# A change to a kernel

A Trainium2 kernel in raw Bass. Each change is traced through the code before it is run; then its result is given, and at the end why.

## The inputs

The reference program's inputs, by name, type and shape:

~~~text
x: float32 [3125, 64]
src: int32 [100000]
dst: int32 [100000]
edge_attr_64: float32 [100000, 64]
edge_type_8: int32 [100000]
edge_weight: float32 [100000]
L0_gnn_W0: float32 [64, 64]
L0_gnn_b0: float32 [64]
L0_gnn_a0: float32 [1, 128]
L0_gnn_ab0: float32 [1]
L0_gnn_W1: float32 [64, 64]
L0_gnn_b1: float32 [64]
L0_gnn_a1: float32 [1, 128]
L0_gnn_ab1: float32 [1]
L0_gnn_W2: float32 [64, 64]
L0_gnn_b2: float32 [64]
L0_gnn_a2: float32 [1, 128]
L0_gnn_ab2: float32 [1]
L1_gnn_u: float32 [16, 64]
L1_gnn_W1a: float32 [128, 128]
L1_gnn_b1a: float32 [128]
L1_gnn_W1b: float32 [128, 64]
L1_gnn_b1b: float32 [64]
L1_gnn_W2a: float32 [192, 128]
L1_gnn_b2a: float32 [128]
L1_gnn_W2b: float32 [128, 64]
L1_gnn_b2b: float32 [64]
L2_gnn_weight: float32 [8, 64, 64]
L2_gnn_self_loop_w: float32 [64, 64]
L3_gnn_W1p: float32 [128, 64]
L3_gnn_b1p: float32 [128]
L3_gnn_W1n: float32 [128, 64]
L3_gnn_b1n: float32 [128]
L3_gnn_W2p: float32 [64, 128]
L3_gnn_b2p: float32 [64]
L3_gnn_W2n: float32 [64, 128]
L3_gnn_b2n: float32 [64]
~~~

## The kernel

This version passes the check below. Parts that the changes do not touch are left out, as marked.

~~~python
import concourse.bass as bass
from concourse import mybir
from contextlib import ExitStack, contextmanager
FP32 = mybir.dt.float32
FP16 = mybir.dt.float16
BF16 = mybir.dt.bfloat16
UINT8 = mybir.dt.uint8
INT32 = mybir.dt.int32
INT16 = mybir.dt.int16
ALU = mybir.AluOpType
ACT = mybir.ActivationFunctionType
AX = mybir.AxisListType
# ... lines 13 to 15 left out
D = 64
H = 128
RELS = 8
TN = 125
NT = N // TN
# ... lines 21 to 29 left out
SLOTS = 3
# ... lines 31 to 37 left out
FIELD = H + 3
# ... lines 39 to 43 left out
FILL = 5
# ... lines 45 to 56 left out
CUTS = (0, 512, 1536, 2560, N)
NQ = len(CUTS) - 1
BANK = 512
# ... lines 60 to 65 left out
WEIGHTS = [(f"W0{l}", D, D) for l in range(3)] + [(f"b_0{l}", P, D) for l in range(3)]
WEIGHTS += [(f"a_src{l}", P, D) for l in range(3)] + [(f"a_dst{l}", P, D) for l in range(3)]
# ... lines 68 to 74 left out
def weight_sources(d):
    row = lambda a: a.partition_broadcast(P)
    column = lambda a: a.rearrange("(n o) -> n o", o=1)
    at = {}
    for l in range(3):
        at[f"W0{l}"] = d[f"L0_gnn_W{l}"]
        at[f"b_0{l}"] = row(d[f"L0_gnn_b{l}"])
        at[f"a_src{l}"] = row(d[f"L0_gnn_a{l}"][0, :])
        at[f"a_dst{l}"] = row(d[f"L0_gnn_a{l}"][1, :])
# ... lines 84 to 97 left out
    def sem(name):
        held.append(nc.alloc_semaphore(f"{tag}_{name}"))
        return held[-1]
# ... lines 101 to 105 left out
        self.eng, self.sem, self.n = eng, sem, 0
    def link(self, ins):
        self.n += 1
        ins.then_inc(self.sem, 1)
        self.eng.wait_ge(self.sem, self.n)
def bin_rows(b):
    row = lambda n: n // TN * P + n % TN
    first, last = row(b * SPAN), row(min(b * SPAN + SPAN, N) - 1)
    if last % P == TN - 1:
        last += P - TN
# ... lines 116 to 125 left out
class Program:
    def __init__(self, nc, ctx, dram):
        self.nc, self.ctx, self.dram = nc, ctx, dram
        sb = self.sb
        self.x = sb("x", [P, NT, D])
        self.h = sb("h", [P, NT, D])
        self.acc = sb("acc", [P, NT, FIELD])
# ... lines 133 to 144 left out
        self.dinv = sb("dinv", [P, NT, 2])
        self.d_low = sb("d_low", [P, NT])
        self.per_node = sb("per_node", [P, 4, NT])
# ... lines 148 to 156 left out
        self.big = sb("big", [P, NT, H])
        self.s_turned = sb("s_turned", [NT, 2, P])
        self.weight = {}
        for name, rows, cols in WEIGHTS:
            self.weight[name] = sb("w_" + name, [rows, cols])
        self.psum = ctx.enter_context(nc.psum_tensor("psum", [P, 8, 512], FP32))
# ... lines 163 to 171 left out
        sb = self.sb
# ... lines 173 to 177 left out
    def sb(self, name, shape, dtype=FP32):
        return self.ctx.enter_context(self.nc.sbuf_tensor(name, shape, dtype))
    def psum_cols(self, first_bank, parts, cols):
        flat = self.psum[:, :, :].rearrange("p b c -> p (b c)")
# ... lines 182 to 186 left out
def setup(k):
    nc, d = k.nc, k.dram
    with ExitStack() as ctx, semaphores(nc, "su") as sem:
        sb = lambda name, shape, dt=FP32: ctx.enter_context(nc.sbuf_tensor(name, shape, dt))
# ... lines 191 to 195 left out
        with nc.Block() as block:
            @block.sync
            def _(sp):
                sp.dma_start(k.x[:, :, :], d["x"].rearrange("(t p) f -> p t f", p=P)).then_inc(loaded, 16)
                for name, source in weight_sources(d).items():
                    sp.dma_start(k.weight[name][:, :], source).then_inc(weights, 16)
# ... lines 202 to 217 left out
            def _(dve):
                v = nc.vector
                v.memset(k.big[:, :, :], 0.0).then_inc(cleared, 1)
                v.memset(k.ones[:, :], 1.0)
                v.memset(k.acc[:, :, :], 0.0)
# ... lines 223 to 228 left out
                magic_round(v, chain, k.bin_first[:, :], bins[:, :], 1.0 / TN, -0.496)
                v.scalar_tensor_tensor(k.bin_first[:, :], k.bin_first[:, :], float(P - TN), bins[:, :], ALU.mult, ALU.add)
# ... lines 231 to 233 left out
def edge_slots(k, meta):
    nc, d = k.nc, k.dram
    with ExitStack() as ctx, semaphores(nc, "es") as sem:
        sb = lambda name, shape, dt=FP32: ctx.enter_context(nc.sbuf_tensor("es_" + name, shape, dt))
# ... lines 238 to 247 left out
        below, link, diag = sb("below", [P, P]), sb("link", [P, P]), sb("diag", [P, P])
        row, prev = sb("row", [1, 2 * P]), sb("prev", [P, 1])
        total, before = sb("total", [P, 1]), sb("before", [P, 2])
        lane_f, tiles_f = sb("lane_f", [P, 1]), sb("tiles_f", [P, 1])
        ps_row, ps_prev = k.psum[0:1, 0, 0:P], k.psum[:, 1, 0:1]
        ps_first, ps_carry = k.psum[:, 2, 0:P], k.psum[:, 3, 0:NT]
        ps_before, ps_all = k.psum[:, 4, 0:1], k.psum[:, 5, 0:1]
        with nc.Block() as block:
# ... lines 256 to 262 left out
            def _(act):
                act.wait_ge(loaded, 4 * 16)
                per = SLOTS * FILL * REC
                flat = k.big[:, :, :].rearrange("p t c -> p (t c)")
                for c in range(0, NCHUNK, FILL):
                    to = k.slots[c * SLOTS * P:(c + FILL) * SLOTS * P, :]
                    act.dma_start(to.rearrange("(p s) f -> p (s f)", p=P), flat[:, 0:per]).then_inc(k.filled, 16)
# ... lines 270 to 278 left out
            def _(dve):
# ... lines 280 to 285 left out
                magic_round(v, chain, d_tile[:, :], dst[:, :], 1.0 / TN, -0.496)
                magic_round(v, chain, d_bin[:, :], dst[:, :], 1.0 / SPAN, -0.496)
                magic_round(v, chain, s_tile[:, :], src[:, :], 1.0 / TN, -0.496)
                pad = float(P - TN)
# ... lines 290 to 297 left out
                dve.sem_inc(row_in, 1)
# ... lines 299 to 303 left out
                dve.sem_inc(row_in, 1)
# ... lines 305 to 325 left out
                dve.sem_inc(row_in, 1)
# ... lines 327 to 348 left out
                dve.sem_inc(row_in, 1)
# ... lines 350 to 422 left out
        at = slice(y * MARK_LOADS, (y + 1) * MARK_LOADS)
        sp.dma_start(self.marks_now[:, at, :], by_group[:, at, :]).then_inc(self.marks_in[y], 16)
def edge_keys(k, att, key_s, key_t, base_s, ramp, win_bounds):
    nc, d = k.nc, k.dram
    with ExitStack() as ctx, semaphores(nc, "ek") as sem:
        sb = lambda name, shape, dt=FP32: ctx.enter_context(nc.sbuf_tensor("ek_" + name, shape, dt))
# ... lines 429 to 442 left out
        with nc.Block() as block:
# ... lines 444 to 468 left out
            def _(dve):
# ... lines 470 to 478 left out
                v.tensor_reduce(low[:, :], dst_rows_f[:, :, :], AX.X, ALU.min)
                v.tensor_reduce(high[:, :], dst_rows_f[:, :, :], AX.X, ALU.max).then_inc(ends_ready, 1)
# ... lines 481 to 484 left out
                magic_round(v, chain, hi[:, :], src[:, :], 1.0 / TN, -0.496)
                v.scalar_tensor_tensor(key_t[:, 0:ET], hi[:, :], -float(TN), src[:, :], ALU.mult, ALU.add)
# ... lines 487 to 493 left out
                chain.link(v.tensor_reduce(ends[:, 0:1], part[:, :], AX.X, ALU.min))
                chain.link(v.tensor_scalar(part[:, :], all_low[:, :], first_t[:, 1:2], -float(2 * ET), ALU.is_gt, ALU.mult))
                chain.link(v.tensor_tensor(part[:, :], part[:, :], tile_no[:, :], ALU.add))
                chain.link(v.tensor_reduce(ends[:, 1:2], part[:, :], AX.X, ALU.max))
# ... lines 498 to 507 left out
def build_counts(k, att, meta):
    nc = k.nc
    PS_SETS = 3
    with ExitStack() as ctx:
        sb = lambda name, shape, dt=FP32: ctx.enter_context(nc.sbuf_tensor("bc_" + name, shape, dt))
# ... lines 513 to 516 left out
        sem = ctx.enter_context(semaphores(nc, "bc"))
# ... lines 518 to 566 left out
        with nc.Block() as block:
            @block.vector
            def _(dve):
# ... lines 570 to 580 left out
                dve.sem_inc(more_used, 1)
                done, blocks = block_count(dve)
                for at in range(NWIN):
# ... lines 584 to 588 left out
                    with dve.Fori(0, steps) as i:
                        dve.wait_ge(more_used, before + i)
                        dve.sem_inc(fence, 1)
# ... lines 592 to 594 left out
            def _(pe):
                def products(y, from_s, from_t, start, used):
# ... lines 597 to 600 left out
                    last.then_inc(used, 1)
                def edge_products(g, j, mark_sum):
# ... lines 603 to 606 left out
                    for t in range(BATCH):
                        last = nc.tensor.matmul(k.psum[:, bank, t * P:(t + 1) * P], attr[j][:, t * P:(t + 1) * P],
                                                k.weight["W1a_edge"][:, :], start=t == 0, stop=True,
# ... lines 610 to 613 left out
                def turn_marks(g, i, job, bank, mark_sum=False):
# ... lines 615 to 617 left out
                    for t in range(a, b):
                        last = nc.tensor.matmul(k.psum[0:GROUP, bank, (t - a) * P:(t - a + 1) * P], above[:, t, :],
# ... lines 620 to 625 left out
                for at in range(NWIN):
# ... lines 627 to 634 left out
                    with pe.Fori(0, steps) as i:
                        pe.wait_ge(more_ready, before + i)
                        pe.sem_inc(fence, 1)
                        products(y, more_s, more_t, False, more_used)
                    nc.regs_add(done, done, steps)
                    if not sides(g, w):
                        pe.wait_ge(more_used, before + steps)
                        pe.sem_inc(summed, 1)
                    for n, x in enumerate(sides(g, w)):
# ... lines 644 to 650 left out
            def _(act):
                def take_window(g, w):
# ... lines 653 to 656 left out
                    nc.scalar.activation(count_cols(g)[:, :, w * WIN:(w + 1) * WIN],
                                         ps[(g * GROUP_WIN + w) % PS_SETS].rearrange("p (t c) -> p t c", c=WIN),
                                         ACT.Copy)\
                        .then_inc(evacuated, 1)
                def take_rec(g, j):
# ... lines 662 to 667 left out
                    nc.scalar.activation(rec[:, j, :, 0:H], k.psum[:, bank, :].rearrange("p (t c) -> p t c", c=P),
                                         ACT.Copy).then_inc(side_taken, 1)
                    first = (g * PRE_JOBS + j) * BATCH
                    nc.scalar.activation(rec[:, j, :, H:REC], meta[:, first:first + BATCH, :], ACT.Copy)\
                        .then_inc(direct_made if j < DIRECT else staged_made, 1)
                def take_marks(g, i, job, bank):
# ... lines 674 to 677 left out
                    nc.scalar.activation(marks[:, a * P:b * P], k.psum[0:GROUP, bank, 0:(b - a) * P], ACT.Copy)\
# ... lines 679 to 682 left out
                nc.scalar.preload_act_table(ACT.Copy)
# ... lines 684 to 725 left out
                    sp.wait_ge(side_taken, (g + 1) * SIDES + PRE_JOBS if g < NGROUP - 1 else ALL_JOBS)
                    sp.dma_start(att.marks[g * GROUP:(g + 1) * GROUP, :], marks[:, :]).then_inc(marks_out, 16)
                def store_counts(g):
                    sp.wait_ge(evacuated, (g + 1) * GROUP_WIN)
                    y, first = g // 2 % 2, g // 2 * 2 * GROUP
                    cols = (g + 1) * GROUP - first
                    sp.dma_start(by_source[:, :, first:first + cols], counts[:, y, :, 0:cols]).then_inc(counts_out[y], 16)
                for j in REC_ORDER:
                    load_attr(0, j)
                for g in range(NGROUP):
                    for j in REC_ORDER:
                        store_rec(g, j)
                        if g + 1 < NGROUP:
                            load_attr(g + 1, j)
                    if g:
                        store_marks(g - 1)
                    if g % 2 or g == NGROUP - 1:
                        store_counts(g)
                store_marks(NGROUP - 1)
                pairs = (NGROUP + 1) // 2
                for y in range(2):
                    sp.wait_ge(counts_out[y], 16 * len(range(y, pairs, 2)))
                sp.wait_ge(marks_out, 16 * NGROUP)
                for j in range(STAGED):
                    sp.wait_ge(rec_out[j], 16 * NGROUP)
def attention_layer(k, layer, att):
    nc = k.nc
    tag, last_layer = f"a{layer}", layer == 2
    PER_BANK = 7
    with ExitStack() as ctx, semaphores(nc, tag) as sem:
        sb = lambda name, shape, dt=FP32: ctx.enter_context(nc.sbuf_tensor(f"{tag}_{name}", shape, dt))
        s_all = k.table[:, :, :].rearrange("p t c -> p (t c)")
        shift_2 = k.big[:, :, :].rearrange("p t c -> p (t c)")
        shift_1 = s_all
        marks, marks_in, staged = att.marks_now, att.marks_in, att.staged
        s_max, d_group, e_top, e_max = (sb(n, [GROUP, NGROUP]) for n in ("s_max", "d_group", "e_top", "e_max"))
        shifts, shifts_t = sb("shifts", [P, 2 * NGROUP]), sb("shifts_t", [2 * NGROUP, P])
        s_low, s_rest = sb("s_low", [P, NT]), sb("s_rest", [P, NT])
        counts, probs = sb("counts", [P, N]), sb("probs", [P, N])
        tops = sb("tops", [P, NPAD])
        chunk = [slice(a, b) for a, b in zip(CUTS, CUTS[1:])]
        s_in, marks_used, step, shift_step = sem("s_in"), sem("marks_used"), sem("step"), sem("shift_step")
        rows_out, d_in = sem("rows_out"), sem("d_in")
        shifts_in = [sem(f"shifts_in{c}") for c in range(NQ)]
        counts_in = [sem(f"counts_in{c}") for c in range(NQ)]
        topped, raised, masked, used = (sem(n) for n in ("topped", "raised", "masked", "used"))
# ... lines 772 to 778 stand in the diff
            @block.sync
            def _(sp):
                def load_counts(s, c):
                    sp.dma_start(counts[:, chunk[c]], att.counts[s * P:(s + 1) * P, chunk[c]]).then_inc(counts_in[c], 16)
                sp.dma_start(s_all, att.score_rows[0, :].partition_broadcast(P)).then_inc(s_in, 16)
                with nc.allow_non_contiguous_dma(reason="a few thousand scores"):
                    sp.dma_start(d_group[:, :], att.score_rows[1, :].rearrange("(g p) -> p g", p=P)[0:GROUP, :])\
                        .then_inc(d_in, 16)
                for c in range(NQ):
                    load_counts(0, c)
                late = range(EARLY_MARKS, NGROUP // MARK_LOADS) if layer == 0 else ()
                for y in late:
                    att.load_marks(sp, y)
                    staged.load(sp)
                for _ in range(MOVED_SEARCH - len(late)):
                    staged.load(sp)
                sp.wait_ge(shift_step, 3)
                sp.dma_start(att.shift_rows.rearrange("a (g p) -> (a g) p", p=GROUP), shifts_t[:, 0:GROUP])\
                    .then_inc(rows_out, 16)
                sp.wait_ge(rows_out, 16)
                for c in range(NQ):
                    a, b = CUTS[c], CUTS[c + 1]
                    for to, row in ((shift_1, 0), (shift_2, 1)):
                        sp.dma_start(to[:, a:b], att.shift_rows[row, a:b].partition_broadcast(P))\
                            .then_inc(shifts_in[c], 16)
                for s in range(NT):
                    if s in MOVED_DENSE[layer]:
                        staged.load(sp)
                    for c in range(NQ):
                        if s + 1 < NT:
                            sp.wait_ge(masked, (s + 1) * NQ + c + 1)
                            load_counts(s + 1, c)
            @block.vector
            def _(dve):
                v, chain = nc.vector, Chain(dve, step)
                for sm in (raised, masked, used):
                    dve.sem_inc(sm, NQ)
# ... lines 816 to 823 stand in the diff
                for g in range(NGROUP):
                    if g % MARK_LOADS == 0:
                        dve.wait_ge(marks_in[g // MARK_LOADS], 16)
                    if g >= 2:
                        dve.wait_ge(marks_used, g - 1)
                    products = (tops[0:GROUP, :], shift_2[0:GROUP, :])[g % 2]
                    v.tensor_tensor_reduce(out=products, in0=marks[:, g, :], in1=s_all[0:GROUP, :],
                                           scale=1.0, scalar=0.0, op0=ALU.mult, op1=ALU.max,
                                           accum_out=s_max[:, g:g + 1]).then_inc(marks_used, 1)
                dve.wait_ge(marks_used, NGROUP)
                dve.wait_ge(d_in, 16)
                chain.link(v.tensor_tensor(e_top[:, :], s_max[:, :], d_group[:, :], ALU.add))
                chain.link(v.scalar_tensor_tensor(e_max[:, :], e_top[:, :], SLOPE, e_top[:, :], ALU.mult, ALU.max))
                v.tensor_tensor(shifts[0:GROUP, 0:NGROUP], d_group[:, :], e_max[:, :], ALU.subtract)
                v.scalar_tensor_tensor(shifts[0:GROUP, NGROUP:2 * NGROUP], d_group[:, :], SLOPE, e_max[:, :],
                                       ALU.mult, ALU.subtract).then_inc(shift_step, 1)
                dve.wait_ge(shift_step, 2)
                v.tensor_copy(shifts_t[:, :], k.psum[0:2 * NGROUP, 7, 0:P]).then_inc(shift_step, 1)
                def top(s, c):
                    cols = chunk[c]
                    dve.wait_ge(masked, s * NQ + c + 1)
                    v.scalar_tensor_tensor(tops[:, cols], shift_1[:, cols], s_rest[:, s:s + 1], shift_2[:, cols],
                                           ALU.add, ALU.max).then_inc(topped, 1)
                def mask(s, c):
                    cols = chunk[c]
                    dve.wait_ge(raised, s * NQ + c + 1 + NQ)
                    dve.wait_ge(counts_in[c], s * 16 + 16)
                    dve.wait_ge(used, s * NQ + c + 1)
                    v.scalar_tensor_tensor(probs[:, cols], tops[:, cols], 1.0, counts[:, cols], ALU.min, ALU.mult)\
                        .then_inc(masked, 1)
                def tile(s, first=False):
                    for c in range(NQ):
                        if first:
                            dve.wait_ge(shifts_in[c], 32)
                        top(s, c)
                        if c >= 2 or not first:
                            mask(*back(s, c))
                for s in range(NT):
                    tile(s, s == 0)
                mask(NT - 1, NQ - 2)
# ... lines 864 to 877 stand in the diff
                    act.wait_ge(topped, s * NQ + c + 1)
                    cols = chunk[c]
                    nc.scalar.activation(tops[:, cols], tops[:, cols], ACT.Exp, bias=s_low[:, s:s + 1])\
                        .then_inc(raised, 1)
                nc.scalar.preload_act_table(ACT.Exp)
# ... lines 883 to 888 stand in the diff
                    staged.scatter(pool)
                if last_layer:
                    staged.finish(pool)
            @block.tensor
            def _(pe):
                pe.wait_ge(shift_step, 1)
                nc.tensor.transpose(k.psum[0:2 * NGROUP, 7, 0:P], shifts[:, :], k.ident[:, :]).then_inc(shift_step, 1)
                def add_up(s, c):
                    pe.wait_ge(masked, s * NQ + c + 1 + NQ)
                    for a in range(CUTS[c], CUTS[c + 1], BANK):
                        b = min(a + BANK, N)
# ... lines 900 to 905 stand in the diff
                pe.wait_ge(sums_taken, 1)
# ... lines 907 to 914 stand in the diff
                        last = nc.tensor.matmul(to, tile, w_next[:, :], start=True, stop=True)
                    if t % PER_BANK == PER_BANK - 1 or t == NT - 1:
                        last.then_inc(turned, 1)
def over_columns(a, count):
    return a.unsqueeze(2).broadcast_to([a.shape[0], a.shape[1], count])
def over_tiles(a, tiles):
    return a.unsqueeze(1).broadcast_to([a.shape[0], tiles, a.shape[1]])
def piece_row(c, every):
    i = c % NT
    return i if every else i // NB * LOOKED_UP + i % NB // 2
def edge_pass(k, tag, kind, pieces, table, width, cols):
    nc = k.nc
    LOADS, READ_AHEAD = 5, 3
    SPELL_AHEAD, LOOK_AHEAD = 6, 3
    ROW_SLOTS, DST_SLOTS, MSG_SLOTS, SUM_SLOTS = 8, 4, 4, 3
    edges, relations = kind == "edges", kind == "relations"
    HOT_SLOTS = 2 if relations else 8
    KEY_BANKS = 2 if edges or relations else 0
    LOOKUPS = [c for c in range(NCHUNK) if by_lookup(c) or not relations]
    FETCHES = [c for c in range(NCHUNK) if c not in LOOKUPS]
    LOOKUP_NO = {c: n for n, c in enumerate(LOOKUPS)}
    FETCH_NO = {c: n for n, c in enumerate(FETCHES)}
    ROW_BANKS = 6 - KEY_BANKS
    looks_up = lambda c: c in LOOKUP_NO
    slots = lambda a, c: a[:, c * SLOTS:(c + 1) * SLOTS]
    with ExitStack() as ctx, semaphores(nc, tag) as sem:
        sb = lambda name, shape, dt=FP32: ctx.enter_context(nc.sbuf_tensor(f"{tag}_{name}", shape, dt))
        described, spelled, hot_made, looked_up = sem("described"), sem("spelled"), sem("hot_made"), sem("looked_up")
        key_taken, rows_taken, msg_made, dst_made = sem("key_taken"), sem("rows_taken"), sem("msg_made"), sem("dst_made")
        added, evacuated, step = sem("added"), sem("evacuated"), sem("step")
        rec_in = [sem(f"rec_in{y}") for y in range(LOADS)]
        rows_in = [sem(f"rows_in{y}") for y in range(ROW_SLOTS)]
        left_in, left_idx, left_rows = sem("left_in"), sem("left_idx"), sem("left_rows")
        left_hot, left_msg, left_sum, left_step = sem("left_hot"), sem("left_msg"), sem("left_sum"), sem("left_step")
        left_free, fence, weighed, squared = sem("left_free"), sem("fence"), sem("weighed"), sem("squared")
        hot_io = [sem(f"hot_io{y}") for y in range(HOT_SLOTS)]
        found = FIELD if edges else width
        hot_dst = sb("hot_dst", [P, DST_SLOTS, SLOTS, BIN_ROWS])
        if edges:
            rec = sb("rec", [P, LOADS, FILL * SLOTS, REC])
            sums = sb("sums", [P, SUM_SLOTS, SLOTS, FIELD])
            square = sb("square", [P, 2, SLOTS * P])
        if relations:
            rows = sb("rows", [P, ROW_SLOTS, SLOTS, width])
            key_rows = sb("key_rows", [P, 2, SLOTS * P], FP16)
# ... lines 960 to 970 left out
        left_dst = k.big
# ... lines 972 to 977 left out
        def key_bank(n):
            return k.psum[:, n % KEY_BANKS, 0:SLOTS * P]
        def row_bank(n):
            if relations:
                return k.psum[:, 2 + 2 * (n % 2):4 + 2 * (n % 2), :]
            return k.psum[:, KEY_BANKS + n % ROW_BANKS, 0:SLOTS * found].rearrange("p (s c) -> p s c", c=found)
        def sum_bank(j):
            return k.psum[0:BIN_ROWS, 6 + j % 2, 0:SLOTS * wide].rearrange("p (w c) -> p w c", c=wide)
        with nc.Block() as block:
            @block.sync
            def _(sp):
                def place(j):
                    sp.wait_ge(evacuated, j + 1)
                    for b in bins_of(j):
                        for m, rows_now, tile, at in bin_parts(b):
                            sp.dma_start(k.acc[at:at + rows_now, tile, 0:wide],
# ... lines 994 to 1031 left out
                with sp.Fori(0, left_count) as i:
                    sp.wait_ge(left_free, i + 1)
                    sp.sem_inc(fence, 1)
                    sp.dma_start(left_rec[:, :], k.slots[bass.ds(i * P + LEFT, P), :]).then_inc(left_in, 16)
            @block.gpsimd
            def _(pool):
                for n, c in enumerate(FETCHES):
# ... lines 1039 to 1046 left out
                with pool.Fori(0, left_count) as i:
                    pool.wait_ge(left_idx, i + 1)
                    pool.sem_inc(fence, 1)
# ... lines 1050 to 1052 left out
            def _(dve):
# ... lines 1054 to 1078 left out
                def hot_target(c):
                    if c >= DST_SLOTS:
                        dve.wait_ge(added, c - DST_SLOTS + 1)
                    to = hot_dst16 if relations and looks_up(c) else hot_dst
                    shape = [P, SLOTS, BIN_ROWS]
                    v.tensor_tensor(to[:, c % DST_SLOTS, :, :], k.bin_lane[:, :].unsqueeze(1).broadcast_to(shape),
# ... lines 1085 to 1095 left out
                def message(c):
                    got = looked(c)
                    if edges:
# ... lines 1099 to 1101 left out
                        v.tensor_tensor(sums[:, c % SUM_SLOTS, :, :], got, rec[:, c // FILL % LOADS, part:part + SLOTS, 0:FIELD],
# ... lines 1103 to 1106 left out
                    to = msg[:, c % MSG_SLOTS, :, :].rearrange("p s (a f) -> p s a f", a=2)
# ... lines 1108 to 1113 left out
                    v.tensor_tensor(to, x, by.unsqueeze(3).broadcast_to([P, SLOTS, 2, D]), ALU.mult)\
# ... lines 1115 to 1134 left out
                dve.sem_inc(left_free, 1)
# ... lines 1136 to 1138 left out
                if relations:
                    chain.link(v.tensor_tensor(k.acc[:, :, 0:D], k.acc[:, :, 0:D], k.acc[:, :, D:2 * D], ALU.add))
                left_count = dve.value_load(k.left_tiles[0:1, 0:1], min_val=1, max_val=EPAD // P)
                with dve.Fori(0, left_count) as i:
                    dve.wait_ge(left_in, i * 16 + 16)
                    dve.sem_inc(fence, 1)
# ... lines 1145 to 1152 left out
                    dve.sem_inc(fence, 1)
# ... lines 1154 to 1175 left out
                    dve.sem_inc(left_msg, 1)
                    dve.wait_ge(left_sum, i + 1)
                    dve.sem_inc(fence, 1)
                    to, main = k.acc, D if relations else H
                    for b in range(0, NT, 4):
                        n = min(4, NT - b)
                        bank = k.psum[:, b // 4, :].rearrange("p (t c) -> p t c", c=P)
                        last = v.tensor_tensor(to[:, b:b + n, 0:main], to[:, b:b + n, 0:main], bank[:, 0:n, 0:main], ALU.add)
                    if edges:
                        last = v.tensor_tensor(k.acc[:, :, H:FIELD], k.acc[:, :, H:FIELD],
                                               k.psum[:, 7, 0:NT * 3].rearrange("p (t c) -> p t c", c=3), ALU.add)
# ... lines 1187 to 1189 left out
            def _(act):
                def take_key(c):
# ... lines 1192 to 1195 left out
                    nc.scalar.activation(key_rows[:, n % 2, :], key_bank(n), ACT.Copy).then_inc(key_taken, 1)
                def take_rows(c):
# ... lines 1198 to 1202 left out
                    nc.scalar.activation(msg[:, n % MSG_SLOTS, 0:2, :], got[:, 0, 0:6 * D].rearrange("p (s c) -> p s c", s=2),
                                         ACT.Copy)
                    nc.scalar.activation(msg[:, n % MSG_SLOTS, 2, :], got[:, 1, 0:3 * D], ACT.Copy).then_inc(msg_made, 1)
                def rectify(c):
# ... lines 1207 to 1209 left out
                    nc.scalar.activation(msg[:, c % MSG_SLOTS, :, :], sums[:, c % SUM_SLOTS, :, :], ACT.Relu)\
                        .then_inc(msg_made, 1)
                def square_key(c):
# ... lines 1213 to 1216 left out
                    nc.scalar.activation(square[:, n % 2, :], key_bank(n), ACT.Square, bias=k.minus_lane[:, 0:1])\
                        .then_inc(squared, 1)
                def hot_source(c):
# ... lines 1220 to 1224 left out
                    nc.scalar.activation(hot_src[:, n % HOT_SLOTS, :], square[:, n % 2, :], ACT.Relu, bias=k.ones[:, 0:1],
                                         scale=-1.0).then_inc(hot_made, 1)
                def evacuate(j):
# ... lines 1228 to 1230 left out
                    nc.scalar.activation(totals[:, j % 2, :, :], sum_bank(j), ACT.Copy).then_inc(evacuated, 1)
                nc.scalar.preload_act_table(ACT.Copy)
# ... lines 1233 to 1248 left out
            def _(pe):
# ... lines 1250 to 1261 left out
                def look_up(c):
# ... lines 1263 to 1268 left out
                    if relations:
                        if n >= 2:
                            pe.wait_ge(msg_made, n - 1)
                        for s in range(SLOTS):
                            to = got[:, s // 2, s % 2 * 3 * D:(s % 2 + 1) * 3 * D]
                            for r in range(RELS):
                                last = nc.tensor.matmul(to, hot_src[:, n % HOT_SLOTS, r, s * P:(s + 1) * P], pieces[:, row, r, :],
# ... lines 1276 to 1285 left out
                def add_up(c):
# ... lines 1287 to 1297 left out
                    for s in range(SLOTS):
                        to, first, y = sum_bank(j)[:, s, :], i == 0 and s == 0, c % DST_SLOTS
                        if relations and looks_up(c):
                            got = msg[:, LOOKUP_NO[c] % MSG_SLOTS, s, :]
                            nc.tensor.matmul(to, hot_dst16[:, y, s, :], got[:, 0:2 * D], start=first, stop=True,
                                             skip_group_check=True)
                            last = nc.tensor.matmul(to[:, 0:D], hot_dst16[:, y, s, :], got[:, 2 * D:3 * D], start=False,
                                                    stop=True, skip_group_check=True)
                        else:
                            got = rows[:, n % ROW_SLOTS, s, :] if relations else msg[:, c % MSG_SLOTS, s, :]
                            last = nc.tensor.matmul(to[:, 0:D] if relations else to, hot_dst[:, y, s, :], got, start=first, stop=True,
# ... lines 1309 to 1319 left out
                with pe.Fori(0, left_count) as i:
                    pe.wait_ge(left_hot, i + 1)
                    pe.wait_ge(left_msg, i + 1)
                    pe.sem_inc(fence, 1)
                    main = D if relations else H
                    got = left_row if relations else left_out
                    for t in range(NT):
                        last = nc.tensor.matmul(k.psum[:, t // 4, t % 4 * P:t % 4 * P + main], left_dst[:, t, :],
                                                left_out[:, 0:main], start=t % 4 == 0, stop=True, skip_group_check=True)
                    if edges:
                        for t in range(NT):
                            last = nc.tensor.matmul(k.psum[:, 7, t * 3:t * 3 + 3], left_dst[:, t, :], left_out[:, H:FIELD],
                                                    start=t == 0, stop=True, skip_group_check=True)
                    last.then_inc(left_sum, 1)
class NodePhase:
    def __init__(self, k, tag):
        self.k, self.tag = k, tag
        self.before = self.load = self.store = self.after = None
# ... lines 1338 to 1345 left out
    def build(self):
        k, nc, tag = self.k, self.k.nc, self.tag
        with ExitStack() as ctx, semaphores(nc, tag) as sem:
# ... lines 1349 to 1367 left out
            with nc.Block() as block:
                @block.vector
                def _(dve):
# ... lines 1371 to 1389 left out
                    v_done = nc.vector.memset(k.per_node[:, 3, 0:1], 0.0)
                    v_done.then_inc(table_ready, 1)
                @block.tensor
                def _(pe):
                    if self.global_bias:
                        nc.tensor.matmul(k.psum[:, 7, 0:1], k.weight["W2a_u"][:, :], k.weight["c_u"][:, :],
# ... lines 1396 to 1433 left out
                    if self.least:
                        pe.wait_ge(self.fold_in, 1)
                        nc.tensor.transpose(k.psum[0:1, 7, 0:P], k.per_node[:, 0, 0:1], k.ident[:, :])\
                            .then_inc(self.fold_out, 1)
                        pe.wait_ge(self.fold_in, 2)
                        nc.tensor.matmul(k.psum[:, 7, 256:257], k.ones[0:1, :], k.per_node[0:1, 0, 1:2],
                                         start=True, stop=True).then_inc(self.fold_out, 1)
                        pe.wait_ge(self.fold_in, 3)
                        nc.tensor.transpose(k.psum[0:NT, 6, 0:P], k.z[:, :, D + 1], k.ident[:, :])
                        nc.tensor.transpose(k.psum[0:NT, 6, P:2 * P], k.d_low[:, :], k.ident[:, :])\
                            .then_inc(self.fold_out, 1)
                @block.scalar
                def _(act):
# ... lines 1447 to 1451 left out
                    def copy(i):
# ... lines 1453 to 1455 left out
                        nc.scalar.activation(turned_in[i % 2][0:self.kdim, :], ps_t[:, :], ACT.Copy).then_inc(copied, 1)
                    if self.load:
                        for i in range(NSTEP):
                            copy(i)
                            if self.w_mid is not None:
                                act.wait_ge(mid_sum, i + 1)
                                nc.scalar.activation(k.node_midT[:, :], ps_mid[:, :], ACT.Relu, bias=self.mid_bias)\
# ... lines 1463 to 1477 left out
                @block.sync
                def _(sp):
                    if self.loads:
                        self.loads(sp)
                    if self.step_table:
                        to, source = self.step_table
                        for i in range(NSTEP):
                            sp.wait_ge(taken, i + 1)
                            sp.dma_start(to[:, i * NB:(i + 1) * NB, :], source(i)).then_inc(self.sent[i % 2], 16)
                        for y in range(2):
                            sp.wait_ge(self.sent[y], 16 * len(range(y, NSTEP, 2)))
                    if self.tables:
                        sp.wait_ge(table_ready, 1)
                        for to, source in self.tables:
                            sp.dma_start(to, source).then_inc(written, 16)
                        sp.wait_ge(written, 16 * len(self.tables))
def root(phase, dve):
    dve.sem_inc(phase.root_in, 1)
def layer_norm(phase, dve, chain, roots):
    k, v = phase.k, phase.k.nc.vector
    mean, spread = k.per_node[:, 0, :], k.per_node[:, 1, :]
    chain.link(v.tensor_reduce(mean, k.h[:, :, :], AX.X, ALU.add))
    chain.link(v.tensor_scalar(mean, mean, -1.0 / D, None, ALU.mult))
    chain.link(v.tensor_tensor(k.h[:, :, :], k.h[:, :, :], over_columns(mean, D), ALU.add))
    chain.link(v.tensor_tensor(k.big[:, :, 0:D], k.h[:, :, :], k.h[:, :, :], ALU.mult))
    chain.link(v.tensor_reduce(spread, k.big[:, :, 0:D], AX.X, ALU.add))
    v.memset(k.var[:, :, 1:2], 1.0)
    v.tensor_scalar(k.var[:, :, 0], spread, 1.0 / D, EPS, ALU.mult, ALU.add).then_inc(phase.root_in, 1)
    dve.wait_ge(phase.root_out, roots)
    chain.link(v.reciprocal(spread, k.std[:, :, 0]))
    chain.link(v.tensor_tensor(k.x[:, :, :], k.h[:, :, :], over_columns(spread, D), ALU.mult))
def divide_by_sum(k, chain, out):
    v = k.nc.vector
    rest = k.per_node[:, 0, :]
    chain.link(v.tensor_scalar(rest, k.acc[:, :, D], 1e-30, None, ALU.max))
    chain.link(v.reciprocal(rest, rest))
    chain.link(v.tensor_tensor(out, k.acc[:, :, 0:D], over_columns(rest, D), ALU.mult))
def attention_nodes(k, layer, att):
    phase, v = NodePhase(k, f"gt{layer}"), k.nc.vector
    w = k.weight
    phase.least = True
    if layer == 0:
        phase.kdim, phase.cols, phase.w_out = D, D, w[f"W0{layer}"][:, :]
        phase.load = lambda i, to: v.tensor_copy(to[:, :, 0:D], k.x[:, bass.ds(i * NB, NB), :])
        phase.store = lambda i, ps: v.tensor_tensor(k.z[:, bass.ds(i * NB, NB), 0:D], ps,
# ... lines 1523 to 1539 stand in the diff
        dve.wait_ge(phase.fold_out, 2)
        chain.link(v.tensor_scalar(k.per_node[:, 0, 2:3], k.psum[:, 7, 256:257], -1.0, None, ALU.add))
        low = k.per_node[:, 0, 2:3]
        v.tensor_scalar(k.z[:, :, D + 1], s, low, None, ALU.subtract)
        chain.link(v.tensor_scalar(k.d_low[:, :], d, w[f"b_att{layer}"][:, :], low, ALU.add, ALU.add))
        dve.sem_inc(phase.fold_in, 1)
        dve.wait_ge(phase.fold_out, 3)
        v.tensor_copy(k.s_turned[:, :, :], k.psum[0:NT, 6, 0:2 * P].rearrange("t (a p) -> t a p", a=2))
    def loads(sp):
        first = min(RING, MOVED_NODES[layer])
        for _ in range(first):
            att.staged.load(sp)
        if layer == 0:
            for y in range(EARLY_MARKS):
                att.load_marks(sp, y)
                att.staged.load(sp)
            first += EARLY_MARKS
        for _ in range(first, MOVED_NODES[layer]):
            att.staged.load(sp)
    def moves(pool):
        for _ in range(MOVED_NODES[layer]):
            att.staged.scatter(pool)
    phase.loads, phase.moves = loads, moves
    phase.after = after
    phase.tables = [(att.score_rows.rearrange("a (t p) -> t a p", p=P), k.s_turned[:, :, :])]
    phase.build()
def split_pieces(k, chain, value, parts, rest):
    v = k.nc.vector
    chain.link(v.tensor_copy(parts[0], value))
    chain.link(v.tensor_tensor(rest, value, parts[0], ALU.subtract))
    chain.link(v.tensor_copy(parts[1], rest))
    chain.link(v.tensor_tensor(parts[2], rest, parts[1], ALU.subtract))
def piece_parts(pieces, cols):
    return [pieces[:, :, i, 0:cols] for i in range(3)]
def edge_table(k, pieces):
    phase, v = NodePhase(k, "et"), k.nc.vector
    phase.kdim, phase.cols, phase.w_out = D, H, k.weight["W1a_node"][:, :]
    phase.roots_before = 1
    def before(dve, chain):
        divide_by_sum(k, chain, k.h[:, :, :])
        chain.link(v.tensor_tensor(k.h[:, :, :], k.h[:, :, :], k.x[:, :, :], ALU.add))
        layer_norm(phase, dve, chain, 1)
    def after(dve, chain):
        v.memset(pieces[:, :, :, H:FIELD], 0.0)
        split_pieces(k, chain, k.table[:, :, :], piece_parts(pieces, H), k.big[:, :, :])
    phase.before, phase.after = before, after
    phase.load = lambda i, to: v.tensor_copy(to[:, :, 0:D], k.x[:, bass.ds(i * NB, NB), :])
    phase.store = lambda i, ps: v.tensor_tensor(k.table[:, bass.ds(i * NB, NB), :], ps,
                                                over_tiles(k.weight["b_1a"][:, :], NB), ALU.add)
    phase.tables = [(k.edge_rows.rearrange("(t p) f -> p t f", p=P), k.table[:, :, :])]
    phase.build()
def edge_mean(k):
    phase, v = NodePhase(k, "em"), k.nc.vector
    phase.kdim, phase.cols, phase.w_out = H, D, k.weight["W1b"][:, :]
    phase.roots_before = 1
    share, any_edge = k.per_node[:, 1, :], k.per_node[:, 2, :]
    def before(dve, chain):
        chain.link(v.tensor_scalar(share, k.acc[:, :, H], 1.0, None, ALU.max))
        chain.link(v.reciprocal(share, share))
        v.tensor_scalar(any_edge, k.acc[:, :, H], 1.0, None, ALU.min)
        v.tensor_copy(k.big[:, :, 0:D], k.x[:, :, :])
        chain.link(v.tensor_scalar(k.var[:, :, :], k.acc[:, :, H + 1:H + 3], 1.0, None, ALU.add))
        dve.sem_inc(phase.root_in, 1)
        dve.wait_ge(phase.root_out, 1)
        chain.link(v.reciprocal(k.dinv[:, :, :], k.std[:, :, :]))
    def store(i, ps):
        mean = k.big[:, bass.ds(i * NB, NB), D:2 * D]
        k.nc.vector.tensor_tensor(k.node_out[:, :, :], over_tiles(k.weight["b_1b"][:, :], NB),
                                  over_columns(k.per_node[:, 2, bass.ds(i * NB, NB)], D), ALU.mult)\
# ... lines 1609 to 1611 left out
    phase.before, phase.store = before, store
    phase.load = lambda i, to: v.tensor_tensor(to[:, :, :], k.acc[:, bass.ds(i * NB, NB), 0:H],
                                           over_columns(k.per_node[:, 1, bass.ds(i * NB, NB)], H), ALU.mult)
    phase.build()
def node_mlp(k):
    phase, v = NodePhase(k, "nm"), k.nc.vector
    phase.kdim, phase.cols = 2 * D, D
    phase.w_mid, phase.w_out = k.weight["W2a"][:, :], k.weight["W2b"][:, :]
    phase.mid_bias = k.per_node[:, 3, 1:2]
    phase.global_bias, phase.roots_after = True, 1
    def before(dve, chain):
        dve.wait_ge(phase.fold_out, 1)
        chain.link(v.tensor_tensor(k.per_node[:, 3, 1:2], k.psum[:, 7, 0:1], k.weight["c_2a"][:, :], ALU.add))
    def after(dve, chain):
        chain.link(v.tensor_tensor(k.h[:, :, :], k.h[:, :, :], over_tiles(k.weight["b_2b"][:, :], NT), ALU.add))
        layer_norm(phase, dve, chain, 1)
    phase.before, phase.after = before, after
    phase.load = lambda i, to: v.tensor_copy(to[:, :, :], k.big[:, bass.ds(i * NB, NB), :])
# ... lines 1630 to 1632 left out
def relation_table(k, pieces):
    phase, v = NodePhase(k, "rt"), k.nc.vector
    rows = RELS * D * NB // H
    wide = [a[:, 0:rows, :].rearrange("p t c -> p (t c)").rearrange("p (t c) -> p t c", c=RELS * D) for a in (k.big, k.table)]
    by_relation = lambda a: a.rearrange("p t (r f) -> p t r f", r=RELS)
    part = lambda i, n: pieces[:, i * LOOKED_UP:(i + 1) * LOOKED_UP, :, n * D:(n + 1) * D]
    phase.kdim, phase.cols, phase.w_out = D, RELS * D, k.weight["Wrel"][:, :]
    phase.load = lambda i, to: v.tensor_copy(to[:, :, 0:D], k.x[:, bass.ds(i * NB, NB), :])
    def take(act, i, ps):
# ... lines 1642 to 1644 left out
        k.nc.scalar.activation(part(i, 0), by_relation(ps[:, 0:NB:2, :]), ACT.Copy)
        return k.nc.scalar.activation(wide[i % 2], ps, ACT.Copy)
# ... lines 1647 to 1657 left out
def near_table(k, pieces):
    phase, v = NodePhase(k, "st"), k.nc.vector
    phase.kdim, phase.cols, phase.w_out = D, D, k.weight["Wself"][:, :]
    phase.roots_after = 1
    phase.load = lambda i, to: v.tensor_copy(to[:, :, 0:D], k.x[:, bass.ds(i * NB, NB), :])
    phase.store = lambda i, ps: v.tensor_tensor(k.h[:, bass.ds(i * NB, NB), :], ps,
                                                k.acc[:, bass.ds(i * NB, NB), 0:D], ALU.add)
    def after(dve, chain):
        chain.link(v.scalar_tensor_tensor(k.h[:, :, :], k.h[:, :, :], 0.0, k.x[:, :, :], ALU.max, ALU.add))
        layer_norm(phase, dve, chain, 1)
        for j in range(2):
            chain.link(v.tensor_tensor(k.table[:, :, j * D:(j + 1) * D], k.x[:, :, :],
                                       over_columns(k.dinv[:, :, j], D), ALU.mult))
        v.tensor_copy(k.near[:, :, 0:D], k.x[:, :, :])
        chain.link(v.tensor_copy(k.near[:, :, D:D + 2], k.dinv[:, :, :]))
        split_pieces(k, chain, k.near[:, :, :], piece_parts(pieces, D + 2), k.big[:, :, 0:D + 2])
    phase.after = after
    phase.tables = [(k.near_rows.rearrange("(t p) f -> p t f", p=P), k.near[:, :, :])]
    phase.build()
def gcn_sum(k, chain):
    v = k.nc.vector
    chain.link(v.tensor_tensor(k.acc[:, :, 0:H], k.acc[:, :, 0:H], k.table[:, :, :], ALU.add))
    chain.link(v.tensor_tensor(k.acc[:, :, 0:D], k.acc[:, :, 0:D], over_columns(k.dinv[:, :, 0], D), ALU.mult))
    chain.link(v.tensor_scalar(k.per_node[:, 0, :], k.dinv[:, :, 1], -1.0, None, ALU.mult))
    chain.link(v.tensor_tensor(k.acc[:, :, D:H], k.acc[:, :, D:H], over_columns(k.per_node[:, 0, :], D), ALU.mult))
def gcn_mid(k, pieces):
    phase, v = NodePhase(k, "gm"), k.nc.vector
    phase.kdim, phase.cols = 2 * D, 2 * D
    phase.w_mid, phase.w_out = k.weight["W3a"][:, :], k.weight["W3b"][:, :]
    phase.mid_bias = k.per_node[:, 3, 1:2]
    def before(dve, chain):
        gcn_sum(k, chain)
        chain.link(v.tensor_tensor(k.per_node[:, 3, 1:2], k.weight["c_3p"][:, :], k.weight["c_3n"][:, :],
                                   ALU.subtract))
    def after(dve, chain):
        for j in range(2):
            part = k.table[:, :, j * D:(j + 1) * D]
            chain.link(v.tensor_tensor(part, part, over_columns(k.dinv[:, :, j], D), ALU.mult))
        split_pieces(k, chain, k.table[:, :, :], piece_parts(pieces, H), k.big[:, :, :])
    phase.before, phase.after = before, after
    phase.load = lambda i, to: v.tensor_copy(to[:, :, :], k.acc[:, bass.ds(i * NB, NB), 0:H])
# ... lines 1699 to 1701 left out
def gcn_finish(k, out):
    phase, v = NodePhase(k, "gf"), k.nc.vector
    phase.roots_after = 1
    def after(dve, chain):
        gcn_sum(k, chain)
        chain.link(v.tensor_tensor(k.h[:, :, :], k.acc[:, :, 0:D], k.acc[:, :, D:H], ALU.add))
        bias = k.node_out[:, 0, :]
        chain.link(v.tensor_tensor(bias, k.weight["b_3p"][:, :], k.weight["b_3n"][:, :], ALU.subtract))
        chain.link(v.tensor_tensor(k.h[:, :, :], k.h[:, :, :], over_tiles(bias, NT), ALU.add))
        chain.link(v.scalar_tensor_tensor(k.h[:, :, :], k.h[:, :, :], 0.0, k.x[:, :, :], ALU.max, ALU.add))
        layer_norm(phase, dve, chain, 1)
    phase.after = after
# ... lines 1714 to 1720 left out
for layer in range(3):
    INPUTS.update({f"L0_gnn_W{layer}": [D, D], f"L0_gnn_b{layer}": [D], f"L0_gnn_a{layer}": [2, D],
                   f"L0_gnn_ab{layer}": [1]})
# ... lines 1724 to 1731 left out
def program(nc, dram, out):
    with ExitStack() as ctx:
# ... lines 1734 to 1741 left out
        with nc.sbuf_tensor("marks_now", [GROUP, NGROUP, NPAD], UINT8) as att.marks_now, semaphores(nc, "am") as sem:
            att.marks_in = [sem(f"marks_in{y}") for y in range(NGROUP // MARK_LOADS)]
            att.staged = StagedRows(k, sem)
            for layer in range(3):
                attention_nodes(k, layer, att)
                attention_layer(k, layer, att)
# ... lines 1748 to 1766 left out
def layout(inputs):
# ... lines 1768 to 1779 left out
    got["x"][:, :TN] = a["x"].reshape(NT, TN, D)
    got["x"] = got["x"].reshape(NPAD, D)
    spread = np.arange(EPAD - E, dtype=a["src"].dtype) % NT * TN
# ... lines 1783 to 1801 left out
def kernel(**inputs):
# ... lines 1803 to 1810 left out
    return run(nc, [arrays], core_ids=[0]).results[0]["out"].reshape(NT, P, D)[:, :TN].reshape(N, D)
~~~

## The check

Each version is built for the chip and then run in the instruction-level simulator with its race detector on. The run must end, and the outputs must be finite and agree with the reference within bounds. A version can fail by a data race, a semaphore race, a deadlock, NaN or inf, wrong values, a read of memory that it has not written, or a refusal by the build. The simulator fills memory that was never written with NaN and refuses most reads of bytes that still belong to an earlier tile.

## Change 1, to the kernel above

~~~diff
--- before.py
+++ after.py
@@ -772,7 +772,11 @@
         sums_taken, turned = sem("sums_taken"), sem("turned")
         sums = k.psum_cols(0, D + 1, N)
         sums_t = s_all[0:D + 1, 0:N]
-        w_next, w_ready = sb("w_next", [D + 1, D + 1]), sem("w_ready")
+        RESULT = D + 1 if last_layer else D + 3
+        w_next, w_ready = sb("w_next", [D + 1, D + 3]), sem("w_ready")
+        w_score, floor = sb("w_score", [D + 1, D]), sb("floor", [D + 1, 1])
+        z_ready, sums_taken_act = sem("z_ready"), sem("sums_taken_act")
+        TAKE = 2 * PER_BANK * TN
         def back(s, c):
             return (s, c - 2) if c >= 2 else (s - 1, c + NQ - 2)
         with nc.Block() as block:
@@ -816,8 +820,19 @@
                 v.memset(shifts[:, :], 0.0)
                 if not last_layer:
                     chain.link(v.memset(w_next[:, :], 0.0))
+                    v.memset(floor[0:D, :], 0.0)
+                    v.memset(floor[D:D + 1, :], 1e-16)
                     v.tensor_copy(w_next[0:D, 0:D], k.weight[f"W0{layer + 1}"][:, :])
-                    v.memset(w_next[D:D + 1, D:D + 1], 1.0).then_inc(w_ready, 1)
+                    v.memset(w_next[D:D + 1, D:D + 1], 1.0)
+                    chain.link(v.tensor_copy(w_next[D:D + 1, 0:D], k.weight[f"b_0{layer + 1}"][D:D + 1, :]))
+                    for j, name in enumerate(("a_src", "a_dst")):
+                        chain.link(v.tensor_tensor(w_score[:, :], w_next[:, 0:D], k.weight[f"{name}{layer + 1}"][0:D + 1, :],
+                                                   ALU.mult))
+                        chain.link(v.tensor_reduce(w_next[:, D + 1 + j:D + 2 + j], w_score[:, :], AX.X, ALU.add))
+                    dve.sem_inc(w_ready, 1)
+                if layer:
+                    v.tensor_tensor(k.z[:, :, 0:D], k.acc[:, :, 0:D], over_columns(k.dinv[:, :, 0], D), ALU.mult)\
+                        .then_inc(z_ready, 1)
                 v.tensor_scalar(s_rest[:, :], k.z[:, :, D + 1], 1.0 - SLOPE, None, ALU.mult)
                 chain.link(v.tensor_scalar(s_low[:, :], k.z[:, :, D + 1], SLOPE, None, ALU.mult))
                 dve.wait_ge(s_in, 16)
@@ -864,14 +879,15 @@
                 mask(NT - 1, NQ - 1)
                 dve.wait_ge(used, NT * NQ + NQ)
                 if last_layer:
-                    v.tensor_copy(sums_t, sums).then_inc(sums_taken, 1)
+                    v.tensor_copy(sums_t[:, 0:TAKE], sums[:, 0:TAKE]).then_inc(sums_taken, 1)
                 else:
-                    v.tensor_scalar(sums_t, sums, 0.0, None, ALU.max).then_inc(sums_taken, 1)
+                    v.tensor_scalar(sums_t[:, 0:TAKE], sums[:, 0:TAKE], floor[:, :], 0.0, ALU.add, ALU.max)\
+                        .then_inc(sums_taken, 1)
                 for b in range(0, NT, PER_BANK):
                     dve.wait_ge(turned, b // PER_BANK + 1)
                     n = min(PER_BANK, NT - b)
-                    v.tensor_copy(k.acc[0:TN, b:b + n, 0:D + 1],
-                                  k.psum[0:TN, b // PER_BANK, 0:n * (D + 1)].rearrange("p (t c) -> p t c", c=D + 1))
+                    v.tensor_copy(k.acc[0:TN, b:b + n, 0:RESULT],
+                                  k.psum[0:TN, b // PER_BANK, 0:n * RESULT].rearrange("p (t c) -> p t c", c=RESULT))
             @block.scalar
             def _(act):
                 def exponentials(s, c):
@@ -883,6 +899,13 @@
                 for s in range(NT):
                     for c in range(NQ):
                         exponentials(s, c)
+                act.wait_ge(used, NT * NQ + NQ)
+                if last_layer:
+                    nc.scalar.activation(sums_t[:, TAKE:], sums[:, TAKE:], ACT.Copy).then_inc(sums_taken_act, 1)
+                else:
+                    act.wait_ge(w_ready, 1)
+                    nc.scalar.activation(sums_t[:, TAKE:], sums[:, TAKE:], ACT.Relu, bias=floor[:, 0:1])\
+                        .then_inc(sums_taken_act, 1)
             @block.gpsimd
             def _(pool):
                 for _ in range(MOVED_SEARCH + len(MOVED_DENSE[layer])):
@@ -900,6 +923,8 @@
                         last = nc.tensor.matmul(sums[:, a:b], k.z[:, s, 0:D + 1], probs[:, a:b], start=s == 0, stop=True,
                                                 skip_group_check=True)
                     last.then_inc(used, 1)
+                if layer:
+                    pe.wait_ge(z_ready, 1)
                 for s in range(NT):
                     for c in range(NQ):
                         add_up(s, c)
@@ -907,8 +932,10 @@
                 if not last_layer:
                     pe.wait_ge(w_ready, 1)
                 for t in range(NT):
-                    at = (t % PER_BANK) * (D + 1)
-                    to, tile = k.psum[0:TN, t // PER_BANK, at:at + D + 1], sums_t[:, t * TN:(t + 1) * TN]
+                    at = (t % PER_BANK) * RESULT
+                    to, tile = k.psum[0:TN, t // PER_BANK, at:at + RESULT], sums_t[:, t * TN:(t + 1) * TN]
+                    if t == TAKE // TN:
+                        pe.wait_ge(sums_taken_act, 1)
                     if last_layer:
                         last = nc.tensor.transpose(to, tile, k.ident[0:D + 1, 0:D + 1])
                     else:
@@ -1523,17 +1550,21 @@
                                                     over_tiles(w[f"b_0{layer}"][:, :], NB), ALU.add)
     else:
         def before(dve, chain):
-            divide_by_sum(k, chain, k.z[:, :, 0:D])
-            chain.link(v.tensor_tensor(k.z[:, :, 0:D], k.z[:, :, 0:D], over_tiles(w[f"b_0{layer}"][:, :], NT), ALU.add))
+            share = k.dinv[:, :, 0]
+            chain.link(v.tensor_scalar(share, k.acc[:, :, D], 1e-30, None, ALU.max))
+            chain.link(v.reciprocal(share, share))
+            for j in range(2):
+                chain.link(v.tensor_tensor(k.per_node[:, 1 + j, :], k.acc[:, :, D + 1 + j], share, ALU.mult))
         phase.before = before
     def after(dve, chain):
         s, d = k.per_node[:, 1, :], k.per_node[:, 2, :]
         z = k.z[:, :, 0:D]
         v.memset(k.z[:, :, D:D + 1], 1.0)
-        chain.link(v.tensor_tensor(k.big[:, :, 0:D], z, over_tiles(w[f"a_src{layer}"][:, :], NT), ALU.mult))
-        v.tensor_tensor(k.big[:, :, D:2 * D], z, over_tiles(w[f"a_dst{layer}"][:, :], NT), ALU.mult)
-        chain.link(v.tensor_reduce(s, k.big[:, :, 0:D], AX.X, ALU.add))
-        chain.link(v.tensor_reduce(d, k.big[:, :, D:2 * D], AX.X, ALU.add))
+        if layer == 0:
+            chain.link(v.tensor_tensor(k.big[:, :, 0:D], z, over_tiles(w[f"a_src{layer}"][:, :], NT), ALU.mult))
+            v.tensor_tensor(k.big[:, :, D:2 * D], z, over_tiles(w[f"a_dst{layer}"][:, :], NT), ALU.mult)
+            chain.link(v.tensor_reduce(s, k.big[:, :, 0:D], AX.X, ALU.add))
+            chain.link(v.tensor_reduce(d, k.big[:, :, D:2 * D], AX.X, ALU.add))
         v.tensor_reduce(k.per_node[:, 0, 0:1], s, AX.X, ALU.min).then_inc(phase.fold_in, 1)
         dve.wait_ge(phase.fold_out, 1)
         v.tensor_reduce(k.per_node[0:1, 0, 1:2], k.psum[0:1, 7, 0:P], AX.X, ALU.min).then_inc(phase.fold_in, 1)
~~~

### Trace

1. The diff, hunk by hunk.
 - Setup: `RESULT` is D+3 = 67 (65 in the last layer). `w_next` widens to [65, 67]. New SBUF `w_score` [65, 64] and `floor` [65, 1], new semaphores `z_ready` and `sums_taken_act`, and `TAKE = 2 * PER_BANK * TN` = 1750.
 - Vector head: fills `floor`, bias row D of `w_next` and two score columns, then raises `w_ready`. With `if layer:` it writes `k.z[:, :, 0:D]` from `k.acc` and `k.dinv` and raises `z_ready`.
 - Vector tail: takes only columns 0:1750 of `sums`, then copies RESULT columns to `k.acc`.
 - Scalar: takes columns 1750:N of `sums`.
 - PE: waits on `z_ready` before `add_up`, and on `sums_taken_act` at t = 14. Output stride is RESULT.
 - `attention_nodes`: `before` computes the share and both scores; `after` keeps the score products for layer 0 only.

2. Shapes. Seven results of 67 columns end at 469, inside the 512 of one bank. `to` is [125, 67], `tile` is [65, 125] and `w_next[:, :]` is [65, 67], so contraction over 65 agrees. In the last layer the transpose writes 65 columns and RESULT is 65. `k.acc` has FIELD = 131 columns, so 0:67 fits. Growth in SBUF is about 270 bytes per partition before padding. The total cannot be formed, because many allocations are left out.

3. Who writes `w_next`? The memset covers all 65 by 67 elements and is linked. Then rows 0:64, columns 0:64 take the weight, [64, 64] takes 1.0, and row 64, columns 0:64 takes the bias. Only the last of these is linked. Could `w_score` read the weight copy too early? The link waits for the later bias copy, and the Trainium skill's PSUM page calls the VectorE queue strict FIFO, so the wait on the later completion covers the earlier writes. Each `w_score` and each reduction is linked, so the overwrite with j = 1 follows the j = 0 reduction. `dve.sem_inc(w_ready, 1)` is a sequencer increment, which alone would not show completion, but it stands after the last link's wait. Starts at partition 64 match on both sides: `w_next[D:D+1, 0:D]` and `b_0[D:D+1, :]`. This closes with `chain.link(v.tensor_reduce(w_next...`.

4. Arithmetic. With S = relu of the feature sums and t = sum of probabilities plus 1e-16, PE yields S·W + t·b in 0:64, t in 64, and S·(W a) + t·(b·a) in 65 and 66. Dividing by t gives z and both scores, bias included. Column 64 of rows 0:64 stays 0 from the memset. A node with no neighbours gets t = 1e-16 and `max` with 1e-30 leaves it, so z = b, as before the change. Partitions 125:128 of `k.acc` are zero from setup's memset; their share is 1e30 and the product is 0, finite. Their scores become 0 instead of b·a. That can move `low`, a common offset: s is lowered by it and d is raised by it, so s + d is unchanged. The minimum still covers all partitions, so shifted s stays at least 1.

5. `k.z` now arrives inside the layer. Does anyone read 0:D sooner? `s_rest` and `s_low` read column D+1. PE's `add_up` reads 0:D+1 after `pe.wait_ge(z_ready, 1)`, which is raised by the multiply itself. Column D is set in `after`'s memset, in the preceding block. The multiply needs `k.dinv[:, :, 0]`, written in `before` of layers 1 and 2 and linked. `after` reads z only under `layer == 0`, and its `s` and `d` are `per_node[:, 1, :]` and `[:, 2, :]`, which are what `before` fills with `1 + j`. PE's earlier transpose precedes the new wait and the Vector write needs nothing from PE, so no cycle forms. `k.acc` is rewritten only at the tail, on the same engine, after the final `used` wait.

6. Tail waits. `used` starts at NQ = 4 and PE adds one per chunk, so NT*4 + 4 requires every matmul. Vector and Scalar both wait for that. `sums_t` aliases `shift_1`. Could Scalar overwrite columns that `top` still reads? The last `used` follows `masked`, which follows `raised`, which follows `topped`, so all reads are over. Scalar's `floor` read is covered by `act.wait_ge(w_ready, 1)`; Vector's own read comes after the links. Copy and Relu appear in every activation set, so the Exp preload does no harm.

7. PE reuse of PSUM. Tiles 0 to 13 read `sums_t` columns 0:1750 and write banks 0 and 1, after `sums_taken`. Scalar's region starts at 1750, in bank 3, so banks 0 and 1 are free of it. At t = 14, columns from 1750 are needed and bank 2 is written: `if t == TAKE // TN` waits for Scalar there. Tile 21 starts bank 3, whose two readers have both signalled by then. Vector's read of bank b waits for `turned` while PE writes the next bank.

8. Do Vector and Scalar share a bank in the split take? 1750 lies in bank 3, which spans 1536:2048. Vector reads 1536:1750 of it and Scalar 1750:2048, on overlapping quadrants, and no semaphore orders the two. The PSUM page says that read against read in one bank and quadrant also collides when both occur in the same cycle. Scalar visits bank 3 first, about 298 elements or 250 ns plus startup. Vector arrives there after 1536 elements, roughly 1.6 µs after its own start. Both are released by the same `used` value, though Scalar could lag. No byte is written by either while the other reads: destinations 0:1750 and 1750:N of `sums_t` are disjoint. This is a bank overlap of reads that is possible by order but unlikely in time. It stays open as the main risk.

9. Operand legality. `floor[:, :]` is a [65, 1] fp32 pointer scalar with 0.0 as the second, immediate scalar. `bias=floor[:, 0:1]` is a per-partition pointer. Vector has one PSUM input in each instruction. Both engines write fp32 SBUF from partition 0. Nothing here is refused.

10. Weighing. Arithmetic, initialization, waits and PSUM reuse close. The riskiest access is Scalar's read of `sums[:, TAKE:]` beside Vector's read of the same bank 3. It has no data conflict and its timing separates the two; PE's later overwrite is closed by `pe.wait_ge(sums_taken_act, 1)`. The forecast is a pass, with a PSUM bank conflict as the likeliest failure.

Verdict before the run: it passes the check (chance of passing: 72 in 100).

### Result

The version failed with a data race.

~~~text
PsumBankConflict: PSUM bank conflict (core 0): Activation READ(psum) and the earlier DVE READ(psum) both use PSUM bank 3, partitions 0-31, and nothing orders them: the earlier instruction is DVE instruction #2505 and engine Activation is only synchronized with DVE instructions through #2504.
Prior Instruction I-27549 : DVE TensorScalarPtr wait:S[a0_used]>=104 out=[dt.float32@table_set:[[3200, 65], [1, 1750]]] in=[dt.float32@psum_set:[[4096, 65], [1, 1750]], dt.float32@a0_floor_set:[[1, 65], [1, 1]], 0] op0=AluOpType.add reverse0=False op1=AluOpType.max reverse1=False apply_transpose=False is_tensor_scalar_addr=False is_scalar_tensor_tensor=False is_tensor_tensor_scan=False negate_second_output=False  update:S[a0_sums_taken]++1
Current Instruction I-27763 : ACT Activation wait:S[a0_w_ready]>=1 out=[dt.float32@table_set+1750:[[3200, 65], [1, 1375]]] in=[dt.float32@psum_set+1750:[[4096, 65], [1, 1375]], dt.float32@a0_floor_set:[[1, 65], [1, 1]], 1, 0] func=ActivationFunctionType.Relu  update:S[a0_sums_taken_act]++1
~~~

## Trying a fix

Step 8 found this: TAKE = 1750 splits bank 3 (1536:2048). DVE #2505 reads [1, 1750], Activation reads psum_set+1750, and a0_used and a0_w_ready order Activation only through #2504. The split must fall on a bank edge; 1536 does and keeps the reads parallel.

~~~diff
--- before.py
+++ after.py
@@ -777,5 +777,5 @@
         w_score, floor = sb("w_score", [D + 1, D]), sb("floor", [D + 1, 1])
         z_ready, sums_taken_act = sem("z_ready"), sem("sums_taken_act")
-        TAKE = 2 * PER_BANK * TN
+        TAKE = 3 * BANK
         def back(s, c):
             return (s, c - 2) if c >= 2 else (s - 1, c + NQ - 2)
~~~

Vector now reads banks 0 to 2 and Scalar banks 3 to 6. TAKE // TN becomes 12, so PE waits for Scalar before tile 12, whose columns 1500:1625 are the first to cross 1536. Tiles 0 to 11 write only banks 0 and 1, which Vector has released. No space or semaphore count changes. What remains is a later fault that the first conflict hid, perhaps in layers 1 and 2. Chance of passing: 88 in 100.

The patched version passed the check.

The run confirms the patch: with `TAKE = 3 * BANK` the check passes, layers 1 and 2 included; the patched version was not run on a chip. It cures the fault, since Vector and Scalar no longer read a common bank. Both halves stay unordered and can overlap, with no part of the change given up. "The split must fall on a bank edge" is too strong: a semaphore ordering the two reads would also do.

## Why change 1 failed

The deciding rule is in the Trainium skill's PSUM page: accesses of two engines to one bank × quadrant must be ordered, reads included, whichever columns they touch. Before the change Vector alone took all of `sums`, and Scalar read no PSUM there, so no second reader could meet it.

On a chip a collision harms only if both meet in one cycle. Vector needs about 1.6 µs to reach bank 3, while Scalar spends about 250 ns there plus startup, so harm is possible but not established (not run).

The trace in hindsight. Step 8 found the exact pair and then discounted it: "a bank overlap of reads that is possible by order but unlikely in time". It let estimated durations stand in for ordering. The check runs with a race detector on and fails a version for a data race, and the PSUM page's rule is to guard by bank × quadrant with a semaphore. Step 8's own sentence, which says that "no semaphore orders the two", therefore decided the case before the run.

Step 10 repeats the slip with "its timing separates the two".

The counts in steps 2, 6, 7 and 8 hold on recount: 469 columns, NT*4 + 4 for `used`, tile 14 at column 1750, and bank 3 for the cut.

To carry over. When one PSUM read is split between Vector and Scalar, check that the cut falls on a bank edge (a multiple of 512 fp32 columns from the start of a bank), that the two reads of the shared bank lie in different 32-partition quadrants, or that a semaphore orders them. Estimated timing is not an order, even for two reads of disjoint columns.
